# A change to a kernel

A Trainium2 kernel in Tile for eight cores. Each change is traced through the code before it is run; then its result is given, and at the end why.

## The inputs

From the reference program:

~~~python
kernel_name = 'mk_seq_preln_d1_jaxref_r8_300691'
~~~

The reference program's inputs, by name, type and shape, before any split over the cores:

~~~text
L0_attn_x: bfloat16 [16, 256, 128]
L0_attn_W_qkv: bfloat16 [128, 384]
L0_attn_ln_gamma: bfloat16 [8]
L0_attn_ln_beta: bfloat16 [8]
L0_attn_W_proj: bfloat16 [128, 128]
L0_attn_b_proj: bfloat16 [128]
L0_ffn_Wqkv: bfloat16 [6, 128, 3072]
L0_ffn_q_scale: bfloat16 [6, 64]
L0_ffn_k_scale: bfloat16 [6, 64]
L0_ffn_Wo: bfloat16 [6, 1024, 128]
L0_ffn_ln_g: bfloat16 [6, 128]
L0_ffn_ln_b: bfloat16 [6, 128]
L0_ffn_W1: bfloat16 [6, 128, 682]
L0_ffn_b1: bfloat16 [6, 682]
L0_ffn_W2: bfloat16 [6, 341, 128]
L0_ffn_b2: bfloat16 [6, 128]
~~~

## The kernel

This version passes the check below. Parts that the changes do not touch are left out, as marked.

~~~python
# ... lines 1 to 4 stand in the diff
BF = mybir.dt.bfloat16
F32 = mybir.dt.float32
A = mybir.AluOpType
F = mybir.ActivationFunctionType
# ... lines 9 to 16 stand in the diff
def input_shard_spec():
    return {"L0_attn_x": (("core_a", "core_b", "hbm"), None, None)}
def _tables():
    half = np.arange(0, 64, 2, dtype=np.float64)
    inv_freq = 1.0 / 10000.0 ** (half / 64)
    t = np.arange(T, dtype=np.float64)
    ang = inv_freq[:, None] * t[None, :]
    base = (half + 0.4 * 64) / (1.4 * 64)
    power = (t - T // 2) / 16
    sc = base[:, None] ** power[None, :]
    c = np.cos(ang)
    tn = np.sin(ang) / c
    perm = np.arange(T).reshape(2, 4, 32).transpose(0, 2, 1).reshape(-1)
    ctab = np.stack([c * sc, (c / sc)[:, perm]], 1) * 1024.0
    ctab = np.tile(ctab, (4, 1, 1)).reshape(128, 2 * T)
    tk = tn[:, perm]
    ttab = np.tile(np.stack([tn, -tn, tk, -tk], 1), (4, 1, 1)).reshape(128, 4 * T)
    p = np.arange(128)
    ident = np.eye(128)
    bd8 = (p[:, None] // 8 == p[None, :] // 8) / 8.0
    j = np.arange(32)
    oneh = (j[None, :] % 4 == p[:, None] // 32) * 1.0
    a = np.arange(32)
    own = np.where(a[None, :] >= p[:, None] % 32, 0.0, -1e30)
    nxt = np.where(a[None, :] <= p[:, None] % 32, 0.0, -1e30)
    mask = np.concatenate([own, nxt], 1)
    hm = np.stack([((p // 8) % 4 == cc) * 1.0 for cc in range(4)], 1)
    onesc = np.stack([np.tile(((np.arange(32) // 8) == cc) * 1.0, (128, 1)) for cc in range(4)], 1).reshape(128, 128)
    parts = dict(ident=ident, hm=hm, bd8=bd8, onesc=onesc, oneh=oneh, mask=mask, ctab=ctab, ttab=ttab)
    off, o = {}, 0
    for k, v in parts.items():
        off[k] = (o, v.shape[1])
        o += v.shape[1]
    return np.concatenate([np.asarray(v, np.float32) for v in parts.values()], 1), off
# ... lines 51 to 62 stand in the diff
                 P="sqk", rb="sqq")
    TWO = ("fa", "fb", "ba", "bb", "bc", "xs", "xf", "vk")
# ... lines 65 to 97 stand in the diff
        self.vi = {}
        r = 0
        def put(name, n, src, cols=(0, 128)):
            nonlocal r
            self.vi[name] = r
            g.dma_start(out=vec[r : r + n, cols[0] : cols[1]], in_=src)
            r += n
        self.vi["qs"] = r
        for qk, key in enumerate(("L0_ffn_q_scale", "L0_ffn_k_scale")):
# ... lines 107 to 113 stand in the diff
        put("lnb", 6, ins["L0_ffn_ln_b"][:, :])
        for ag in range(2):
# ... lines 116 to 149 stand in the diff
        self.L = {}
    def setup1(self):
# ... lines 152 to 158 stand in the diff
        nv = self.nv
        ct, dt, a0 = self.tabs
# ... lines 161 to 172 stand in the diff
        for j in range(2):
            nc.vector.tensor_copy(selr[:, :, j], idv[:, :, j, 0:4].rearrange("p c r -> p r c").unsqueeze(3)
                                  .broadcast_to((128, 4, 2, 64)))
        self.c["selb"] = selb[:].rearrange("p a b c -> p (a b c)")
        self.c["selr"] = selr[:].rearrange("p a b c d -> p (a b c d)")
# ... lines 178 to 212 stand in the diff
        self.L[l] = dict(W=W, Wo=Wo, W1=W1, W2=W2)
    def prep_layer(self, l):
        nc = self.nc
# ... lines 216 to 229 stand in the diff
                nc.tensor.matmul(pb[0:k, ag * 3 + c : ag * 3 + c + 1], W1[:, ag * DI + o : ag * DI + o + k],
                                 self.vTb[:, self.vi["lnb"] + l : self.vi["lnb"] + l + 1], start=True, stop=True)
        vi = self.vi["b1_00"] + l
        bv = b1[:].rearrange("p (a c) -> p a c", a=2)
        pbv = pb[:, 0:6].rearrange("p (a c) -> p a c", a=2)
        vv = self.vT[:, vi : vi + 31 : 6].rearrange("p (a c) -> p a c", a=2)
# ... lines 236 to 261 stand in the diff
        va = self.ps()
        nc.tensor.matmul(va[:, 0:T], self.c["ones"], sq[:], start=True, stop=True)
# ... lines 264 to 269 stand in the diff
        else:
            nc.vector.scalar_tensor_tensor(out, xc[:, 0:T], g, rs[:], A.mult, A.mult)
    def attn0(self, b):
        nc, c = self.nc, self.c
        px = self.ps(dt=BF, shape=(128, 1024))
        for t in range(2):
            nc.tensor.transpose(px[:, 128 * t : 128 * t + 128], self.xin[:, 2 * b + t, :], c["ident"])
        xT = self.w(b, "xT", [T], F32)
        nc.vector.tensor_copy(xT[:], px[:, 0:T])
        xb = self.w(b, "xb", [T])
        nc.vector.tensor_copy(xb[:], px[:, 0:T])
        z = self.w(b, "z", [T])
        self.ln(b, xb[:], lambda xc, rs: nc.vector.tensor_tensor(z[:], xc, rs, A.mult))
        yield
        gam = self.v0[:, 0:1]
# ... lines 285 to 291 stand in the diff
            pv = self.ps()
            nc.tensor.matmul(pv[:, 0:T], c["bd8"], sq[:], start=True, stop=True)
            lg = self.w(b, f"q0l{qk}", [T], F32)
            self.act(lg[:], pv[:, 0:T], F.Ln, bias=1e-5)
            rs = self.w(b, f"q0r{qk}", [T], F32)
            self.act(rs[:], lg[:], F.Exp, scale=-0.5)
            q = self.w(b, f"q0n{qk}", [T])
            nc.vector.scalar_tensor_tensor(q[:], pq[:, 0:T], gam, rs[:], A.mult, A.mult)
            qn.append(q)
        q = self.w(b, "q0f", [T])
        nc.vector.tensor_scalar(q[:], qn[0][:], bet, None, A.add)
        km = self.w(b, "k0m", [4, T])
        hmf = self.hmf
        for cc in range(4):
# ... lines 306 to 312 stand in the diff
                    Vm[:, w2, cc].rearrange("p (R k) -> p R k", R=4)[:, :, 8 * cc : 8 * cc + 8],
                    pv[:, 0:128].rearrange("p (R k) -> p R k", R=4)[:, :, 8 * cc : 8 * cc + 8], F.Copy)
        yield
        P = self.w(b, "P", [4, 4, 2, 64])
        for Rp in range(2):
            S = [self.ps("so") for _ in range(2)]
            for cc in range(4):
                for w2 in range(2):
                    for u in range(2):
                        for Ri in range(2):
                            R = 2 * Rp + Ri
                            t0 = 128 * w2 + 64 * u
                            nc.tensor.matmul(S[Ri][64 * u : 64 * u + 64, (cc * 2 + w2) * 64 : (cc * 2 + w2) * 64 + 64],
                                             km[32 * R : 32 * R + 32, cc, t0 : t0 + 64],
                                             q[32 * R : 32 * R + 32, t0 : t0 + 64], start=True, stop=True)
            for Ri in range(2):
                self.act(P[:, 2 * Rp + Ri].rearrange("p a b c -> p (a b c)"), S[Ri][:], F.Exp)
        yield
        O = [self.ps("so") for _ in range(2)]
        for od in range(2):
            for w2 in range(2):
                for cc in range(4):
                    for R in range(4):
                        for u in range(2):
                            col = od * 128 + w2 * 64
                            lh = Vm[64 * u : 64 * u + 64, w2, cc, 32 * R : 32 * R + 32] if od == 0 else \
                                c["onesc"][64 * u : 64 * u + 64, 32 * cc : 32 * cc + 32]
                            nc.tensor.matmul(O[u][32 * R : 32 * R + 32, col : col + 64], lh,
                                             P[64 * u : 64 * u + 64, R, cc, w2, :], start=cc == 0, stop=cc == 3)
        On = self.w(b, "O0n", [2, 2, 64])
        for u in range(2):
            lg = self.w(b, f"o0l{u}", [128], F32)
            self.act(lg[:], O[u][:, 128:256], F.Ln)
            rs = self.w(b, f"o0r{u}", [128], F32)
            self.act(rs[:], lg[:], F.Exp, scale=-1.0)
            nc.vector.tensor_tensor(On[:, :, u], O[u][:, 0:128].rearrange("p (w q) -> p w q", w=2),
                                    rs[:].rearrange("p (w q) -> p w q", w=2), A.mult)
        y = self.ps()
        nc.tensor.matmul(y[:, 0:T], self.Wp0[:], On[:].rearrange("p a b c -> p (a b c)"), start=True, stop=True)
        x1 = self.w(b, "x1", [T], F32)
        bp = self.v0[:, 2:3]
        nc.vector.scalar_tensor_tensor(x1[:], y[:, 0:T], bp, xT[:], A.add, A.add)
        x1b = self.w(b, "x1b", [T])
        nc.vector.scalar_tensor_tensor(x1b[:], y[:, 0:T], bp, xT[:], A.add, A.add)
        yield
# ... lines 358 to 361 left out
        def skew(xc, rs):
            nc.vector.tensor_tensor(xf[0:64, 0:T], xc[0:64, :], rs[0:64, :], A.mult)
            nc.vector.tensor_tensor(xf[64:128, 1 : T + 1], xc[64:128, :], rs[64:128, :], A.mult)
# ... lines 365 to 368 left out
    def layer(self, b, l):
        nc, c = self.nc, self.c
        L = self.L[l]
# ... lines 372 to 374 left out
        raw = [self.w(b, "rawq", [4, 2, T]), self.w(b, "rawk", [4, 2, T])]
# ... lines 376 to 378 left out
        def rawp(qk):
            for g in range(4):
                pq = self.ps("ev")
# ... lines 382 to 387 left out
                eng = nc.vector if qk == 1 else nc.gpsimd
                r2 = raw[qk][:, g].rearrange("p h t -> p (h t)")
                eng.tensor_tensor(sq[qk][:, g].rearrange("p h t -> p (h t)"), r2, r2, A.mult)
        def rmsp(qk):
            with self.hp(200 if qk == 1 else 100):
# ... lines 393 to 400 left out
                self.act(rr[:], lg[:], F.Exp, scale=-0.5)
                for g2 in range(2):
                    pr = self.ps()
                    for gi in range(2):
                        g = 2 * g2 + gi
                        nc.tensor.matmul(pr[:, gi * T : gi * T + T], c["selb"][:, 128 * g : 128 * g + 128], rr[:],
                                         start=True, stop=True)
                    nc.vector.scalar_tensor_tensor(
                        rC[qk][:, 2 * g2 : 2 * g2 + 2], pr[:].rearrange("p (g t) -> p g t", g=2), 1e12 / 1024,
                        c["ctab"][:, qk * T : qk * T + T].unsqueeze(1).broadcast_to((128, 2, T)), A.min, A.mult)
        vq = self.w(b, "vq", [4, 2, T])
        def rotp(qk, G):
            gs = slice(2 * G, 2 * G + 2)
            u = raw[qk]
            v = vq[:, gs] if qk == 0 else self.w(b, "vk", [2, 2, T])[:]
            tt = c["ttab"][:, 2 * T * qk : 2 * T * qk + 2 * T].rearrange("p (h t) -> p h t", h=2)
            if qk == 0 and G == 1:
                for g in (2, 3):
                    nc.gpsimd.tensor_tensor(u[:, g], raw[qk][:, g], rC[qk][:, g].unsqueeze(1).broadcast_to((128, 2, T)), A.mult)
                    nc.gpsimd.tensor_tensor(vq[:, g, ::-1], u[:, g], tt, A.mult)
                return
            nc.vector.tensor_tensor(u[:, gs], raw[qk][:, gs], rC[qk][:, gs].unsqueeze(2).broadcast_to((128, 2, 2, T)), A.mult)
            nc.vector.tensor_tensor(v[:, :, ::-1], u[:, gs], tt.unsqueeze(1).broadcast_to((128, 2, 2, T)), A.mult)
            if qk == 1:
                nc.vector.tensor_tensor(kr[:, gs], u[:, gs], v, A.add)
                for r in range(4):
                    nc.sync.dma_start(
                        out=self.kbd[b][32 * r : 32 * r + 32, gs, :, :, r].rearrange("p g h w t -> p (g h w) t"),
                        in_=kr[32 * r : 32 * r + 32, gs].rearrange("p g h (w t) -> p (g h w) t", w=2))
        rawp(1)
        yield
        rawp(0)
        yield
        rmsp(1)
        yield
        V = self.w(b, "V", [8, 4, 64])
        Wv = L["W"][:, 2048:3072].rearrange("p (g r d) -> p r g d", g=4, r=4)
        for w2 in range(4):
            pv = self.ps("ev")
            for wi in range(2):
                w = 2 * w2 + wi
                for r in range(4):
                    nc.tensor.matmul(pv[32 * r : 32 * r + 32, wi * 256 : wi * 256 + 256].rearrange("p (g d) -> p g d", g=4),
                                     xs[:, 32 * w : 32 * w + 32], Wv[:, r], start=True, stop=True)
            self.act(V[:, 2 * w2 : 2 * w2 + 2].rearrange("p w g d -> p (w g d)"), pv[:], F.Copy)
        rotp(1, 0)
        yield
        rotp(1, 1)
        rmsp(0)
        yield
        rotp(0, 0)
        yield
        rotp(0, 1)
        yield
# ... lines 455 to 460 stand in the diff
                for h in range(2):
                    for q in (raw[0], vq):
                        nc.tensor.matmul(S[:, 64 * w : 64 * w + n],
                                         self.kbd[b][:, g, h, w // 4].rearrange("p r (a w) -> p (r a) w", w=4)[:, :, w % 4],
                                         q[:, g, h, 32 * w : 32 * w + n], start=False,
                                         stop=(w == 7 and h == 1 and q is vq), skip_group_check=True)
            self.act(P[:, g].rearrange("p w t -> p (w t)"), S[:], F.Exp, scale=8.0)
            if g == 1:
                yield
        dn = self.ps()
# ... lines 471 to 476 left out
        rec = self.w(b, "rec", [T])
        with self.hp():
            self.act(lg[:], dn[:, 0:T], F.Ln)
            self.act(rec[:], lg[:], F.Exp, scale=-1.0)
        yield
        rb = self.w(b, "rb", [4, 2, T])
        for r in range(4):
            pr = self.ps("ev")
            for j in range(2):
                nc.tensor.matmul(pr[:, j * T : j * T + T], c["selr"][:, 128 * (2 * r + j) : 128 * (2 * r + j) + 128],
                                 rec[:], start=True, stop=True)
            self.act(rb[:, r], pr[:].rearrange("p (j t) -> p j t", j=2), F.Copy)
        On = self.On[b]
        for rp in range(2):
            O = [self.ps("so") for _ in range(2)]
            for j in range(2):
                for w in range(8):
                    n = 64 if w < 7 else 32
                    for ri in range(2):
                        for cc in range(2):
                            g, r = 2 * cc + j, 2 * rp + ri
                            nc.tensor.matmul(O[ri][64 * cc : 64 * cc + 64, j * T + 32 * w : j * T + 32 * w + n],
                                             V[32 * r : 32 * r + 32, w, g, :], P[32 * r : 32 * r + 32, g, w, 0:n],
                                             start=w == 0, stop=w == 7, skip_group_check=True)
            for ri in range(2):
                r = 2 * rp + ri
                nc.vector.tensor_tensor(On[:, r, :, 1 : T + 1], O[ri][:].rearrange("p (j t) -> p j t", j=2), rb[:, r], A.mult)
        yield
        y = self.ps()
        WoV = L["Wo"][:].rearrange("p r j n -> p (r j) n")
        for r in range(4):
            for j in range(2):
                for hf in range(2):
                    nc.tensor.matmul(y[64 * hf : 64 * hf + 64, 0 : T + 1], WoV[:, j * 4 + r, 64 * hf : 64 * hf + 64],
                                     On[:, r, j, 1 - hf : 258 - hf], start=(r == 0 and j == 0), stop=(r == 3 and j == 1))
        xs2 = self.w(b, "xs", [T + 1])
        xa = self.w(b, "xa", [T + 1], F32)
        with self.hp():
            nc.vector.tensor_tensor(xs2[:], y[:, 0 : T + 1], self.xf[b][:], A.add)
        nc.vector.tensor_tensor(xa[:], y[:, 0 : T + 1], self.xf[b][:], A.add)
        xn = self.w(b, "xn", [T])
        with self.hp():
            self.ln(b, xs2[:, 0:T], xn[:], self.vT[:, self.vi["lng"] + l : self.vi["lng"] + l + 1])
        yield
        ge = self.w(b, "ge", [3, T])
        hh = self.hh[b]
        pf = []
        with self.hp():
            for ci, (o, k) in enumerate(CH):
# ... lines 526 to 540 stand in the diff
                for hf in range(2):
                    nc.tensor.matmul(y2[64 * hf : 64 * hf + 64, 0 : T + 1], L["W2"][0:k2, ci, 64 * hf : 64 * hf + 64],
                                     hh[0:k2, ci, 1 - hf : 258 - hf], start=ci == 0, stop=ci == 2)
            xsn = self.w(b, "xs", [T + 1])
            nc.vector.tensor_tensor(xsn[:], y2[:, 0 : T + 1], xa[:], A.add)
        xf = self.w(b, "xf", [T + 1], F32)
        nc.vector.tensor_tensor(xf[:], y2[:, 0 : T + 1], xa[:], A.add)
        self.xf[b], self.xs[b] = xf, xsn
        yield
    def fin(self, b):
        nc = self.nc
        xo = self.w(b, "xo", [T])
        xf, x1 = self.xf[b], self.x1[b]
        nc.vector.tensor_tensor(xo[0:64, :], xf[0:64, 0:T], x1[0:64, :], A.add)
        nc.vector.tensor_tensor(xo[64:128, :], xf[64:128, 1 : T + 1], x1[64:128, :], A.add)
        for t in range(2):
            pt = self.ps(dt=BF, shape=(128, 1024))
            nc.tensor.transpose(pt[:, 0:128], xo[:, t::2], self.c["ident"])
            nc.vector.tensor_copy(self.mine[:, b, t], pt[:, 0:128])
        yield
    def stream(self, b):
        at = self.attn0(b)
        with self.hp(400 if b == 0 else 0):
            next(at)
        if b == 0:
            self.setup1()
        yield
        with self.hp(400 if b == 0 else 0):
            next(at)
        yield
        if b == 0:
            self.setup2()
            self.load_layer(0)
            with self.hp(400):
                next(at)
            yield
            self.setup3()
            with self.hp(400):
                next(at)
# ... lines 580 to 596 stand in the diff
    def run(self):
# ... lines 598 to 625 stand in the diff
                              in_=every.rearrange("p r (b f) -> p r b f", b=2))
def kernel(tc: tile.TileContext, ins: dict, outs: list) -> None:
    K(tc, ins, outs).run()
~~~

## The check

Each version is built for the chip and then run in the instruction-level simulator with its race detector on. The run must end, and the outputs must be finite and agree with the reference within bounds. A version can fail by a data race, a semaphore race, a deadlock, NaN or inf, wrong values, a read of memory that it has not written, or a refusal by the build. The simulator fills memory that was never written with NaN and refuses most reads of bytes that still belong to an earlier tile. Tile gives a tile its slot at its first write; tiles of one tag take their slots in the order in which the code first writes them, while other ready work may be reordered; a deadlock over slots is found when the kernel is built. The race detector takes semaphore waits and drains, with what follows from them, as order. Queue order serves between TensorE's matmuls and transposes, except in the row-tile case below; on another engine it does not order a compute instruction's write after an earlier compute instruction's read, whatever the distance. It also counts as data races, when nothing orders them, two engines on one PSUM bank and 32-partition quadrant, reads included; two matmuls from different row tiles of one tiling mode into one bank and quadrant; and two Pool instructions in which different Q7 cores both read or both write the same 16 partitions, the cores being counted from each operand's start partition. A wait on an engine's compute instruction covers its earlier compute instructions. Most reads of SBUF or PSUM bytes last written under another tensor's name are refused, padding included.

## Change 1, to the kernel above

~~~diff
--- before.py
+++ after.py
@@ -1,4 +1,4 @@
-import math
+from contextlib import nullcontext
 import numpy as np
 import concourse.tile as tile
 from concourse import mybir
@@ -9,8 +9,8 @@
 LNEXP = "natural_log_exp_and_others"
 GELU = "gelu_and_others"
 DEPTH = 6
-OFFSET = 1
-PAUSE = 6
+BIAS = 18.0
+PSUM = {"ev": 2, "so": 3, "ho": 1, "tr": 2}
 T = 256
 DI = 341
 CH = ((0, 128), (128, 128), (256, 85))
@@ -51,12 +51,327 @@
 def _npbf(x):
     import ml_dtypes
     return x.astype(ml_dtypes.bfloat16)
+LN_FUNCS = (F.Ln, F.Exp)
+BW = {"SP": 0.05, "ACT": 0.05, "POOL": 0.5}
+def _side(t):
+    out, cur = [], None
+    for tok in t.replace("(", " ( ").replace(")", " ) ").split():
+        if tok == "(":
+            cur = []
+        elif tok == ")":
+            out.append(cur)
+            cur = None
+        elif cur is not None:
+            cur.append(tok)
+        else:
+            out.append([tok])
+    return out
+def _rearrange(arr, pat, **sizes):
+    lhs, rhs = (_side(t) for t in pat.split("->"))
+    dims = []
+    for grp, n in zip(lhs, arr.shape):
+        known = 1
+        for x in grp:
+            known *= sizes.get(x, 1)
+        for x in grp:
+            if x not in sizes:
+                sizes[x] = n // known
+        dims += grp
+    arr = arr.reshape([sizes[x] for x in dims])
+    order = [x for grp in rhs for x in grp]
+    arr = arr.transpose([dims.index(x) for x in order])
+    return arr.reshape([int(np.prod([sizes[x] for x in grp])) for grp in rhs])
+class View:
+    def __init__(self, tile_, arr, ops):
+        self.tile, self.arr, self.ops = tile_, arr, ops
+    @property
+    def shape(self):
+        return self.arr.shape
+    def __getitem__(self, i):
+        return View(self.tile, self.arr[i], self.ops + [lambda v: v[i]])
+    def rearrange(self, p, **k):
+        return View(self.tile, _rearrange(self.arr, p, **k), self.ops + [lambda v: v.rearrange(p, **k)])
+    def unsqueeze(self, i):
+        return View(self.tile, np.expand_dims(self.arr, i), self.ops + [lambda v: v.unsqueeze(i)])
+    def broadcast_to(self, sh):
+        return View(self.tile, np.broadcast_to(self.arr, sh), self.ops + [lambda v: v.broadcast_to(sh)])
+    def bitcast(self, dt):
+        return View(self.tile, self.arr[:, ::2], self.ops + [lambda v: v.bitcast(dt)])
+    def real(self):
+        v = self.tile.get()
+        for f in self.ops:
+            v = f(v)
+        return v
+class Lazy:
+    def __init__(self, make, shape, dtype, name):
+        self.make, self.shape, self.dtype, self.name, self.t = make, list(shape), dtype, name, None
+        self.arr = np.arange(int(np.prod(shape)), dtype=np.int32).reshape(self.shape)
+        self.row = int(np.prod(self.shape[1:]))
+    def __getitem__(self, i):
+        return View(self, self.arr[i], [lambda v: v[i]])
+    def get(self):
+        if self.t is None:
+            self.t = self.make()
+        return self.t
+class Op:
+    __slots__ = ("eng", "fn", "dur", "preds", "succs", "npred", "ready", "prio", "start", "end", "tab", "mark", "bias",
+                 "alloc", "mode", "dma", "idx", "tiles")
+class Rec:
+    def __init__(self, nc):
+        self.nc = nc
+        self.ops, self.acc = [], {}
+        self.psum, self.rot, self.tag_of = {}, {}, {}
+        self.mark, self.bias = None, 0.0
+        for name, eng in (("vector", "DVE"), ("scalar", "ACT"), ("tensor", "PE"), ("gpsimd", "POOL"), ("sync", "SP")):
+            setattr(self, name, Eng(self, eng, getattr(nc, name)))
+    def tile(self, t, tag, bufs, psum):
+        name = t.name
+        if psum:
+            self.psum[name] = tag
+        else:
+            self.rot.setdefault((tag, bufs), []).append(name)
+    @staticmethod
+    def region(v):
+        a = v.arr
+        f = a[0] % v.tile.row
+        return v.tile.name, int(a.flat[0]) // v.tile.row, int(a[-1].flat[0]) // v.tile.row + 1, int(f.min()), int(f.max()) + 1
+    def add(self, eng, obj, m, a, k):
+        aps = [x for x in list(a) + list(k.values()) if isinstance(x, View)]
+        out = k["out"] if "out" in k else a[0]
+        op = Op()
+        op.idx, op.eng, op.mark, op.bias = len(self.ops), eng, self.mark, self.bias
+        self.mark = None
+        real = lambda x: x.real() if isinstance(x, View) else x
+        op.fn = lambda: getattr(obj, m)(*[real(x) for x in a], **{n: real(x) for n, x in k.items()})
+        op.preds, op.succs, op.tiles = {}, [], set()
+        op.tab = op.alloc = op.mode = op.dma = None
+        free = int(np.prod(out.shape[1:]))
+        isps = lambda x: x.tile.name in self.psum
+        anyps = any(isps(x) for x in aps)
+        if m == "dma_start":
+            op.dur = BW[eng]
+            n = int(np.prod(out.shape)) * 2
+            op.dma = n / 180e3 if "kbd" in out.tile.name else n / 330e3
+        elif eng == "PE":
+            kk, mm = a[1].shape[0], a[1].shape[-1]
+            q = lambda v: 32 if v <= 32 else 64 if v <= 64 else 128
+            op.mode = (q(kk), q(mm))
+            op.dur = max(0.026, free / 2400 + 0.003)
+        elif eng == "ACT":
+            op.dur = (0.051 if isps(a[1]) else 0.092) + free / 1200
+            if any(isinstance(k.get(x), View) for x in ("bias", "scale")):
+                op.dur += 0.093
+            f = a[2]
+            op.tab = "G" if f == F.Gelu else "L" if f in LN_FUNCS else None
+        elif eng == "DVE":
+            bf = all(x.tile.dtype == BF for x in aps) and not anyps
+            sp = 1.0
+            if bf and m == "tensor_tensor":
+                sp = 2.0
+            elif bf and m in ("tensor_copy", "tensor_scalar", "memset"):
+                sp = 4.0
+            elif m == "reciprocal":
+                sp = 0.125
+            op.dur = 0.065 + free / 960 / sp
+        else:
+            op.dur = 0.03 + free / 1200 if m == "memset" else 0.09 + 2 * free / 1000
+        for x in aps:
+            wr = x is out
+            name, p0, p1, f0, f1 = self.region(x)
+            op.tiles.add(name)
+            lst = self.acc.setdefault(name, [])
+            for (q0, q1, g0, g1, o, w) in lst:
+                if (wr or w) and o is not op and p0 < q1 and q0 < p1 and (
+                        (f0 < g1 and g0 < f1) or (wr and w and name in self.psum)):
+                    self.edge(o, op, raw=w)
+            lst.append((p0, p1, f0, f1, op, wr))
+            if name in self.psum and len(lst) == 1:
+                op.alloc = name
+            elif name in self.psum and lst[0][4] is not op:
+                self.edge(lst[0][4], op, raw=False)
+        self.ops.append(op)
+        return op
+    def edge(self, a, b, raw=True):
+        if a.dma is not None:
+            lat = ("d", 0)
+        elif a.eng == b.eng:
+            lat = 0.0 if a.eng == "PE" or not raw else 0.13
+        else:
+            lat = 0.18
+        cur = b.preds.get(a.idx)
+        if cur is None or (isinstance(cur, float) and (isinstance(lat, tuple) or lat > cur)):
+            b.preds[a.idx] = lat
+    def schedule(self):
+        ops = self.ops
+        for (tag, bufs), names in self.rot.items():
+            for i in range(bufs, len(names)):
+                prev = self.acc.get(names[i - bufs], [])
+                nxt = self.acc.get(names[i], [])
+                if not nxt:
+                    continue
+                for x in prev:
+                    for y in nxt:
+                        if x[4] is not y[4] and (y[5] or y is nxt[0]):
+                            self.edge(x[4], y[4], raw=False)
+        for o, nx in zip(ops, ops[1:]):
+            o.succs = []
+            if o.mark == "mask":
+                for p, lat in nx.preds.items():
+                    if p != o.idx:
+                        o.preds.setdefault(p, lat)
+        ops[-1].succs = []
+        for o in ops:
+            o.npred = len(o.preds)
+            for p, lat in o.preds.items():
+                ops[p].succs.append((o, lat))
+        full = lambda o, lat: (2.3 + o.dma) if isinstance(lat, tuple) else lat
+        indeg = [o.npred for o in ops]
+        order = [o for o in ops if o.npred == 0]
+        for o in order:
+            for s2, _ in o.succs:
+                indeg[s2.idx] -= 1
+                if indeg[s2.idx] == 0:
+                    order.append(s2)
+        assert len(order) == len(ops)
+        for o in reversed(order):
+            o.prio = o.dur + max([full(o, lat) + s2.prio for s2, lat in o.succs], default=0.0)
+        for o in ops:
+            o.prio += o.bias
+            o.ready = 0.0
+        left = {}
+        for o in ops:
+            for t in o.tiles:
+                if t in self.psum:
+                    left[t] = left.get(t, 0) + 1
+        slots = {tag: [0.0] * n for tag, n in PSUM.items()}
+        tend = {}
+        avail = {e: [] for e in ("DVE", "ACT", "PE", "POOL", "SP")}
+        free = {e: 0.0 for e in avail}
+        for o in ops:
+            if o.npred == 0:
+                avail[o.eng].append(o)
+        rem = [o.npred for o in ops]
+        table, gleft, dmafree = "L", 0, 1.0
+        lastmode = None
+        out = []
+        n = 0
+        INF = 1e18
+        while n < len(ops):
+            best = None
+            for e, lst in avail.items():
+                t_e, cand = INF, None
+                for o in lst:
+                    r = o.ready
+                    if o.alloc is not None:
+                        sl = slots[self.psum[o.alloc]]
+                        r = max(r, min(sl)) if sl else INF
+                    if o.tab is not None and table == "G" and o.tab == "L":
+                        r = INF
+                    if table == "G" and o.alloc is not None and o.mark != "pf" and self.psum[o.alloc] == "so":
+                        r = INF
+                    if o.tab == "G" and table == "L":
+                        r = max(r, free[e]) + 1.28
+                    r = max(r, free[e])
+                    if r < t_e - 0.03 or (cand is not None and r < t_e + 0.03 and o.prio > cand.prio):
+                        t_e, cand = min(r, t_e) if cand is not None and r >= t_e else r, o
+                if cand is not None and (best is None or t_e < best[0]):
+                    best = (t_e, e)
+            assert best is not None and best[0] < INF, "no runnable op"
+            t_e, e = best
+            cand, cr = None, 0
+            for o in avail[e]:
+                r = o.ready
+                if o.alloc is not None:
+                    sl = slots[self.psum[o.alloc]]
+                    r = max(r, min(sl)) if sl else INF
+                if o.tab == "L" and table == "G":
+                    r = INF
+                if table == "G" and o.alloc is not None and o.mark != "pf" and self.psum[o.alloc] == "so":
+                    r = INF
+                if r <= t_e + 0.03 and (cand is None or o.prio > cand.prio) and not (o.tab == "G" and table == "L" and False):
+                    cand, cr = o, r
+            if cand is None:
+                for o in avail[e]:
+                    if o.tab == "G" and table == "L":
+                        cand, cr = o, o.ready
+            o = cand
+            avail[e].remove(o)
+            start = max(free[e], cr)
+            if o.tab == "G" and table == "L":
+                out.append((start, len(out), "G"))
+                start = max(start, free[e]) + 1.28
+                table, gleft = "G", 3
+            d = o.dur
+            if e == "PE":
+                if lastmode is not None and lastmode != o.mode:
+                    d += 0.1
+                lastmode = o.mode
+            o.start, o.end = start, start + d
+            out.append((start, len(out), o))
+            if o.tab == "G":
+                gleft -= 1
+                if gleft == 0:
+                    out.append((o.end, len(out), "L"))
+                    table = "L"
+                    o_end2 = o.end + 1.28
+                else:
+                    o_end2 = o.end
+            elif o.mark == "pregelu" and slots["so"]:
+                out.append((o.end, len(out), "G"))
+                table, gleft = "G", 3
+                o_end2 = o.end + 1.28
+            else:
+                o_end2 = o.end
+            free[e] = o_end2
+            n += 1
+            done = o.end
+            if o.dma is not None:
+                st = max(o.end + 1.3, dmafree)
+                dmafree = st + o.dma
+                done = dmafree + 0.9
+            if o.alloc is not None:
+                sl = slots[self.psum[o.alloc]]
+                sl.remove(min(sl))
+            for t in o.tiles:
+                if t in self.psum:
+                    left[t] -= 1
+                    tend[t] = max(tend.get(t, 0.0), done)
+                    if left[t] == 0:
+                        slots[self.psum[t]].append(tend[t] + 0.18)
+            for s2, lat in o.succs:
+                s2.ready = max(s2.ready, done + (0.0 if isinstance(lat, tuple) else lat))
+                rem[s2.idx] -= 1
+                if rem[s2.idx] == 0:
+                    avail[s2.eng].append(s2)
+        out.sort(key=lambda x: (x[0], x[1]))
+        return [x[2] for x in out], max(o.end for o in ops)
+    def emit(self, tc):
+        order, est = self.schedule()
+        self.est = est
+        with tc.manual_schedule():
+            self.nc.scalar.preload_act_table_set(LNEXP)
+            for o in order:
+                if o == "G":
+                    self.nc.scalar.preload_act_table_set(GELU)
+                elif o == "L":
+                    self.nc.scalar.preload_act_table_set(LNEXP)
+                else:
+                    o.fn()
+class Eng:
+    def __init__(self, rec, eng, obj):
+        self._r, self._e, self._o = rec, eng, obj
+    def __getattr__(self, m):
+        return lambda *a, **k: self._r.add(self._e, self._o, m, a, k)
 class K:
     def __init__(self, tc, ins, outs):
-        self.tc, self.nc, self.ins, self.outs = tc, tc.nc, ins, outs
-    def ps(self, tag="ms", shape=(128, 512), dt=F32):
+        self.tc, self.ins, self.outs = tc, ins, outs
+        self.nc = Rec(tc.nc)
+    def ps(self, tag="tr", shape=(128, 512), dt=F32):
         self.n = getattr(self, "n", 0) + 1
-        return self.pp.tile(list(shape), dt, name=f"ps{self.n}", tag=tag, bufs=2 if tag == "ev" else 3)
+        nm = f"ps{self.n}"
+        t = Lazy(lambda: self.pp.tile(list(shape), dt, name=nm, tag=tag, bufs=PSUM[tag]), shape, dt, nm)
+        self.nc.tile(t, tag, PSUM[tag], True)
+        return t
     SHARE = dict(q0l0="fa", q0l1="fa", q0r0="fb", q0r1="fb", lnlg="fa", lnrs="fb", lk="fa", lq="fa", dlg="fa",
                  o0l0="fa", o0l1="fa", o0r0="fb", o0r1="fb", lnsq="ba", q0s0="ba", q0s1="ba", q0n0="bb", q0n1="bb",
                  xb="bc", z="bd", x1b="bc", q0f="bd2", xn="bc", O0n="bd", xo="bc", xn0="fb",
@@ -65,33 +380,42 @@
     def w(self, b, name, shape, dt=BF):
         self.n = getattr(self, "n", 0) + 1
         tag = self.SHARE.get(name, name)
-        return self.wp.tile([128] + list(shape), dt, name=f"{name}_{b}_{self.n}", tag=f"{tag}_{b}",
-                            bufs=2 if tag in self.TWO else 1)
-    def hp(self, n=200):
-        return self.tc.high_priority(offset=n)
+        bufs = 2 if tag in self.TWO else 1
+        sh, nm = [128] + list(shape), f"{name}_{b}_{self.n}"
+        t = Lazy(lambda: self.wp.tile(sh, dt, name=nm, tag=f"{tag}_{b}", bufs=bufs), sh, dt, nm)
+        self.nc.tile(t, f"{tag}_{b}", bufs, False)
+        return t
+    def lt(self, shape, dt, name, tag):
+        t = Lazy(lambda: self.lp.tile(list(shape), dt, name=name, tag=tag), shape, dt, name)
+        self.nc.tile(t, "lp" + tag, 2, False)
+        return t
+    def tile(self, shape, dt, name):
+        return Lazy(lambda: self.cp.tile(list(shape), dt, name=name), shape, dt, name)
+    def hp(self, n=0):
+        return nullcontext()
     def setup(self):
         nc, ins = self.nc, self.ins
         cp = self.cp
         tab, off = _tables()
-        dt = nc.inline_tensor(_npbf(tab), name="ctables")
+        dt = nc.nc.inline_tensor(_npbf(tab), name="ctables")
         x = ins["L0_attn_x"]
         g = nc.gpsimd
-        self.xin = cp.tile([128, 4, 128], BF, name="xin")
-        vec0 = cp.tile([32, 128], BF, name="vec0")
-        vec = cp.tile([96, 128], BF, name="vec")
+        self.xin = self.tile([128, 4, 128], BF, name="xin")
+        vec0 = self.tile([32, 128], BF, name="vec0")
+        vec = self.tile([96, 128], BF, name="vec")
         nc.vector.memset(vec0[:], 0.0)
         nc.vector.memset(vec[:], 0.0)
         nc.sync.dma_start(out=self.xin[:], in_=x[:, :, :].rearrange("b (t p) c -> p (b t) c", p=128))
-        ct = cp.tile([128, tab.shape[1]], BF, name="ct")
+        ct = self.tile([128, tab.shape[1]], BF, name="ct")
         a0 = off["oneh"][0]
         nc.scalar.dma_start(out=ct[:, 0:a0], in_=dt[:, 0:a0])
-        self.W0 = cp.tile([128, 384], BF, name="W0")
+        self.W0 = self.tile([128, 384], BF, name="W0")
         nc.sync.dma_start(out=self.W0[:], in_=ins["L0_attn_W_qkv"][:, :])
         for r, key in enumerate(("L0_attn_ln_gamma", "L0_attn_ln_beta")):
             nc.scalar.dma_start(out=vec0[r : r + 1, :].rearrange("o (h d) -> o h d", d=8),
                                 in_=ins[key][:].unsqueeze(0).unsqueeze(0).broadcast_to((1, 16, 8)))
         nc.scalar.dma_start(out=vec0[2:3, :], in_=ins["L0_attn_b_proj"][:].unsqueeze(0))
-        self.Wp0 = cp.tile([128, 128], BF, name="Wp0")
+        self.Wp0 = self.tile([128, 128], BF, name="Wp0")
         nc.sync.dma_start(out=self.Wp0[:], in_=ins["L0_attn_W_proj"][:, :])
         self.c = {k: ct[:, o : o + n] for k, (o, n) in off.items()}
         self.tabs = (ct, dt, a0)
@@ -107,7 +431,7 @@
             g.dma_start(out=vec[r : r + 12, :].rearrange("a (q p) -> a q p", q=4),
                         in_=ins[key][:, :].rearrange("l (h p) -> (l h) p", h=2).unsqueeze(1).broadcast_to((12, 4, 32)))
             r += 12
-        qsb = cp.tile([128, 2, 6, 64], BF, name="qsb")
+        qsb = self.tile([128, 2, 6, 64], BF, name="qsb")
         for qk, key in enumerate(("L0_ffn_q_scale", "L0_ffn_k_scale")):
             g.dma_start(out=qsb[:, qk], in_=ins[key][:, :].unsqueeze(0).broadcast_to((128, 6, 64)))
         put("lng", 6, ins["L0_ffn_ln_g"][:, :])
@@ -116,34 +440,34 @@
             for c, (o, n) in enumerate(CH):
                 put(f"b1_{ag}{c}", 6, ins["L0_ffn_b1"][:, ag * DI + o : ag * DI + o + n], (0, n))
         self.vec, self.nv, self.qraw, self.vec0 = vec, r, qsb, vec0
-        cen = cp.tile([128, 128], BF, name="cen")
-        ones = cp.tile([128, 128], BF, name="ones")
+        cen = self.tile([128, 128], BF, name="cen")
+        ones = self.tile([128, 128], BF, name="ones")
         nc.vector.memset(ones[:], 1.0 / 128)
         nc.vector.tensor_scalar(cen[:], self.c["ident"], 1.0 / 128, None, A.subtract)
         self.c["cen"], self.c["ones"], self.c["seld"] = cen[:], ones[:], self.c["oneh"]
-        W0c = cp.tile([128, 2, 16, 8], BF, name="W0c")
+        W0c = self.tile([128, 2, 16, 8], BF, name="W0c")
         self.W0c = W0c
         src = self.W0[:, 0:256].rearrange("p (h d) -> p h d", d=8)
-        s0 = cp.tile([128, 32], F32, name="s0")
+        s0 = self.tile([128, 32], F32, name="s0")
         nc.vector.tensor_reduce(s0[:], src, axis=mybir.AxisListType.X, op=A.add)
         nc.vector.tensor_scalar(s0[:], s0[:], 0.125, None, A.mult)
         nc.vector.tensor_tensor(W0c[:].rearrange("p a h d -> p (a h) d"), src,
                                 s0[:].unsqueeze(2).broadcast_to((128, 32, 8)), A.subtract)
-        self.hmf = cp.tile([128, 4], F32, name="hmf")
+        self.hmf = self.tile([128, 4], F32, name="hmf")
         nc.vector.tensor_copy(self.hmf[:], self.c["hm"])
         self.kbd, self.Vm, self.On, self.hh, self.acc = [], [], [], [], []
         for b in range(2):
-            vm = cp.tile([128, 2, 4, 128], BF, name=f"Vm{b}")
+            vm = self.tile([128, 2, 4, 128], BF, name=f"Vm{b}")
             g.memset(vm[:].rearrange("p a b c -> p (a b c)").bitcast(F32), 0.0)
             self.Vm.append(vm)
         for b in range(2):
-            kb = cp.tile([128, 4, 2, 2, 4, 128], BF, name=f"kbd{b}")
+            kb = self.tile([128, 4, 2, 2, 4, 128], BF, name=f"kbd{b}")
             g.memset(kb[:].rearrange("p a b c d e -> p (a b c d e)").bitcast(F32), 0.0)
             self.kbd.append(kb)
-            on = cp.tile([128, 4, 2, 258], BF, name=f"On{b}")
+            on = self.tile([128, 4, 2, 258], BF, name=f"On{b}")
             g.memset(on[:, :, :, ::257], 0.0)
             self.On.append(on)
-            hh = cp.tile([128, 3, 258], BF, name=f"hh{b}")
+            hh = self.tile([128, 3, 258], BF, name=f"hh{b}")
             g.memset(hh[:, :, ::257], 0.0)
             g.memset(hh[64:96, 2, 1:257], 1.0)
             self.hh.append(hh)
@@ -152,7 +476,7 @@
         nc, cp = self.nc, self.cp
         pv = self.ps()
         nc.tensor.matmul(pv[:, 0:32], self.vec0[:], self.c["ident"][0:32, 0:32], start=True, stop=True)
-        self.v0 = cp.tile([128, 4], F32, name="v0")
+        self.v0 = self.tile([128, 4], F32, name="v0")
         nc.vector.tensor_copy(self.v0[:], pv[:, 0:4])
     def setup2(self):
         nc, cp = self.nc, self.cp
@@ -161,12 +485,12 @@
         nc.sync.dma_start(out=ct[:, a0:], in_=dt[:, a0:])
         pv = self.ps()
         nc.tensor.matmul(pv[:, 0:nv], self.vec[0:nv, :], self.c["ident"][0:nv, 0:nv], start=True, stop=True)
-        self.vT = cp.tile([128, nv], F32, name="vT")
+        self.vT = self.tile([128, nv], F32, name="vT")
         nc.vector.tensor_copy(self.vT[:], pv[:, 0:nv])
-        self.vTb = cp.tile([128, nv], BF, name="vTb")
+        self.vTb = self.tile([128, nv], BF, name="vTb")
         nc.vector.tensor_copy(self.vTb[:], pv[:, 0:nv])
-        selb = cp.tile([128, 4, 4, 32], BF, name="selb")
-        selr = cp.tile([128, 4, 2, 2, 64], BF, name="selr")
+        selb = self.tile([128, 4, 4, 32], BF, name="selb")
+        selr = self.tile([128, 4, 2, 2, 64], BF, name="selr")
         idv = self.c["ident"].rearrange("p (c j x) -> p c j x", c=2, j=2)
         nc.vector.tensor_copy(selb[:], self.c["ident"].rearrange("p (g x) -> p g x", g=4)[:, :, 0:4].unsqueeze(3)
                               .broadcast_to((128, 4, 4, 32)))
@@ -178,35 +502,35 @@
     def setup3(self):
         nc, cp = self.nc, self.cp
         q0 = self.vi["qs"]
-        qv = cp.tile([128, 24], F32, name="qv")
-        t1 = cp.tile([128, 24], F32, name="t1")
+        qv = self.tile([128, 24], F32, name="qv")
+        t1 = self.tile([128, 24], F32, name="t1")
         nc.vector.tensor_tensor(t1[:], self.vT[:, q0 : q0 + 24], self.vT[:, q0 : q0 + 24], A.mult)
         nc.vector.tensor_scalar(t1[:], t1[:], 1e-24, 2e-12, A.is_lt, A.mult)
         nc.vector.tensor_tensor(qv[:], self.vT[:, q0 : q0 + 24], t1[:], A.add)
         nc.vector.scalar_tensor_tensor(qv[:], qv[:], 2.0**-20, qv[:], A.mult, A.mult)
-        inv = cp.tile([128, 24], F32, name="inv")
+        inv = self.tile([128, 24], F32, name="inv")
         nc.vector.reciprocal(inv[:], qv[:])
-        self.wsel = cp.tile([128, 24, 32], BF, name="wsel")
+        self.wsel = self.tile([128, 24, 32], BF, name="wsel")
         nc.vector.tensor_tensor(self.wsel[:], self.c["oneh"].unsqueeze(1).broadcast_to((128, 24, 32)),
                                 inv[:].unsqueeze(2).broadcast_to((128, 24, 32)), A.mult)
-        t2 = cp.tile([128, 768], F32, name="t2")
+        t2 = self.tile([128, 768], F32, name="t2")
         qf = self.qraw[:].rearrange("p a b c -> p (a b c)")
         nc.vector.tensor_tensor(t2[:], qf, qf, A.mult)
         nc.vector.tensor_scalar(t2[:], t2[:], 1e-24, 2e-12, A.is_lt, A.mult)
-        self.qsb = cp.tile([128, 2, 6, 2, 32], BF, name="qsbc")
+        self.qsb = self.tile([128, 2, 6, 2, 32], BF, name="qsbc")
         nc.vector.tensor_tensor(self.qsb[:].rearrange("p a b c d -> p (a b c d)"), qf, t2[:], A.add)
     def load_layer(self, l):
         nc, ins = self.nc, self.ins
         n = lambda s: f"{s}{l}"
-        W = self.lp.tile([128, 3072], BF, name=n("W"), tag="W")
+        W = self.lt([128, 3072], BF, n("W"), "W")
         nc.sync.dma_start(out=W[:], in_=ins["L0_ffn_Wqkv"][l, :, :])
-        Wo = self.lp.tile([128, 4, 2, 128], BF, name=n("Wo"), tag="Wo")
+        Wo = self.lt([128, 4, 2, 128], BF, n("Wo"), "Wo")
         src = ins["L0_ffn_Wo"][l, :, :].rearrange("(c jr d) n -> c d jr n", c=2, jr=8, d=64)
         for c in range(2):
             nc.sync.dma_start(out=Wo[64 * c : 64 * c + 64].rearrange("p r j n -> p (r j) n"), in_=src[c])
-        W1 = self.lp.tile([128, 2 * DI], BF, name=n("W1"), tag="W1")
+        W1 = self.lt([128, 2 * DI], BF, n("W1"), "W1")
         nc.sync.dma_start(out=W1[:], in_=ins["L0_ffn_W1"][l, :, :])
-        W2 = self.lp.tile([128, 3, 128], BF, name=n("W2"), tag="W2")
+        W2 = self.lt([128, 3, 128], BF, n("W2"), "W2")
         nc.sync.dma_start(out=W2[:, 0:2], in_=ins["L0_ffn_W2"][l, 0:256, :].rearrange("(c p) n -> p c n", c=2))
         nc.sync.dma_start(out=W2[0:85, 2], in_=ins["L0_ffn_W2"][l, 256:341, :])
         nc.sync.dma_start(out=W2[85:86, 2], in_=ins["L0_ffn_b2"][l : l + 1, :])
@@ -216,14 +540,14 @@
         n = lambda s: f"{s}{l}"
         L = self.L[l]
         W, W1 = L["W"], L["W1"]
-        Ws = self.lp.tile([128, 2, 4, 2, 4, 32], BF, name=n("Ws"), tag="Ws")
+        Ws = self.lt([128, 2, 4, 2, 4, 32], BF, n("Ws"), "Ws")
         for qk in (1, 0):
             for h in range(2):
                 nc.gpsimd.tensor_tensor(
                     Ws[:, qk, :, h],
                     W[:, qk * 1024 : qk * 1024 + 1024].rearrange("p (g r h d) -> p g r h d", g=4, r=4, h=2)[:, :, :, h],
                     self.qsb[:, qk, l, h].unsqueeze(1).unsqueeze(1).broadcast_to((128, 4, 4, 32)), A.mult)
-        b1 = self.lp.tile([128, 6], F32, name=n("b1e"), tag="b1e")
+        b1 = self.lt([128, 6], F32, n("b1e"), "b1e")
         pb = self.ps()
         for ag in range(2):
             for c, (o, k) in enumerate(CH):
@@ -236,26 +560,11 @@
         nc.vector.tensor_tensor(bv[:, :, 0:2], pbv[:, :, 0:2], vv[:, :, 0:2], A.add)
         nc.vector.tensor_tensor(bv[0:85, :, 2], pbv[0:85, :, 2], vv[0:85, :, 2], A.add)
         L["Ws"], L["b1"] = Ws, b1
-    def dep(self, a, b):
-        self.tc.add_manual_dep(a.ins, b.ins.name,
-                               mybir.DependencyInfo(mybir.DependencyClass.NoSync, mybir.DependencyReason.DATA),
-                               reason="act table order")
     def act(self, out, in_, f, **kw):
-        i = self.nc.scalar.activation(out, in_, f, **kw)
-        if f in (F.Ln, F.Exp, F.Gelu):
-            self.dep(i, self.tab)
-            self.users.append(i)
-        return i
-    def table(self, name):
-        i = self.nc.scalar.preload_act_table_set(name)
-        for u in self.users:
-            self.dep(i, u)
-        if self.tab is not None:
-            self.dep(i, self.tab)
-        self.tab, self.users = i, []
+        return self.nc.scalar.activation(out, in_, f, **kw)
     def ln(self, b, xb, out, g=None):
         nc = self.nc
-        xc = self.ps()
+        xc = self.ps("ho")
         nc.tensor.matmul(xc[:, 0:T], self.c["cen"], xb, start=True, stop=True)
         sq = self.w(b, "lnsq", [T])
         self.act(sq[:], xc[:, 0:T], F.Square)
@@ -264,6 +573,8 @@
         lg = self.w(b, "lnlg", [T], F32)
         self.act(lg[:], va[:, 0:T], F.Ln, bias=1e-5)
         rs = self.w(b, "lnrs", [T], F32)
+        if g is not None:
+            nc.mark = "pregelu"
         self.act(rs[:], lg[:], F.Exp, scale=-0.5)
         if g is None:
             out(xc[:, 0:T], rs[:])
@@ -285,7 +596,7 @@
         bet = self.v0[:, 1:2]
         qn = []
         for qk in range(2):
-            pq = self.ps()
+            pq = self.ps("so")
             nc.tensor.matmul(pq[:, 0:T], self.W0c[:, qk].rearrange("p h d -> p (h d)"), z[:], start=True, stop=True)
             sq = self.w(b, f"q0s{qk}", [T])
             self.act(sq[:], pq[:, 0:T], F.Square)
@@ -306,7 +617,7 @@
             nc.vector.tensor_scalar(km[:, cc], qn[1][:], bet, hmf[:, cc : cc + 1], A.add, A.mult)
         Vm = self.Vm[b]
         for w2 in range(2):
-            pv = self.ps()
+            pv = self.ps("ev")
             nc.tensor.matmul(pv[:, 0:128], z[:, 128 * w2 : 128 * w2 + 128], self.W0[:, 256:384], start=True, stop=True)
             for cc in range(4):
                 nc.scalar.activation(
@@ -455,6 +766,7 @@
         P = self.w(b, "P", [4, 8, 64])
         for g in range(4):
             S = self.ps("so")
+            nc.mark = "mask"
             nc.tensor.matmul(S[:].rearrange("p (w t) -> p w t", w=8), c["ident"], c["mask"].unsqueeze(1).broadcast_to((128, 8, 64)), start=True, stop=False, skip_group_check=True)
             for w in range(8):
                 n = 64 if w < 7 else 32
@@ -526,15 +838,13 @@
                 p = self.ps("so")
                 pf.append(p)
                 for ag in (1, 0):
+                    nc.mark = "pf"
                     nc.tensor.matmul(p[0:k, ag * T : ag * T + T], L["W1"][:, ag * DI + o : ag * DI + o + k], xn[:],
                                      start=True, stop=True)
             for ci, (o, k) in enumerate(CH):
-                if ci == 0:
-                    self.table(GELU)
                 self.act(ge[0:k, ci], pf[ci][0:k, T : 2 * T], F.Gelu, bias=L["b1"][0:k, 3 + ci : 4 + ci])
                 nc.vector.scalar_tensor_tensor(hh[0:k, ci, 1 : T + 1], pf[ci][0:k, 0:T], L["b1"][0:k, ci : ci + 1],
                                                ge[0:k, ci], A.add, A.mult)
-            self.table(LNEXP)
             y2 = self.ps()
             for ci, (o, k) in enumerate(CH):
                 k2 = 86 if ci == 2 else k
@@ -580,17 +890,11 @@
             self.prep_layer(0)
             yield
         yield from at
-        if b == 1:
-            for _ in range(PAUSE):
-                yield
         for l in range(DEPTH):
             it = self.layer(b, l)
             for i, _ in enumerate(it):
-                if b == 1 and l + 1 < DEPTH and i == 1:
+                if b == 0 and l + 1 < DEPTH and i == 9:
                     self.load_layer(l + 1)
-                if b == 0 and l + 1 < DEPTH and i == 9:
-                    if l + 1 not in self.L:
-                        self.load_layer(l + 1)
                     self.prep_layer(l + 1)
                 yield
         yield from self.fin(b)
@@ -598,28 +902,19 @@
         tc, nc = self.tc, self.nc
         with tc.sbuf_pool(name="cp", bufs=1) as self.cp, tc.sbuf_pool(name="lp", bufs=2) as self.lp, \
                 tc.sbuf_pool(name="wp", bufs=1) as self.wp, tc.psum_pool(name="pp", bufs=6) as self.pp:
-            self.mine = self.cp.tile([128, 2, 2, 128], BF, name="mine")
-            self.tab, self.users = None, []
-            self.table(LNEXP)
+            self.mine = self.tile([128, 2, 2, 128], BF, name="mine")
             self.setup()
             self.x1, self.xf, self.xs = [None, None], [None, None], [None, None]
-            s = [self.stream(0), self.stream(1)]
-            done = [False, False]
-            i = 0
-            while not all(done):
-                for b in range(2):
-                    if b == 1 and i < OFFSET:
-                        continue
-                    if not done[b]:
-                        try:
-                            next(s[b])
-                        except StopIteration:
-                            done[b] = True
-                i += 1
-            every = self.kbd[0][:, 0:2].rearrange("p g h w r t -> p (g h w r t)").rearrange("p (r f) -> p r f", r=8)
+            for b in range(2):
+                nc.bias = BIAS if b == 0 else 0.0
+                for _ in self.stream(b):
+                    pass
+            nc.emit(tc)
+            nc = nc.nc
+            every = self.kbd[0][:, 0:2].real().rearrange("p g h w r t -> p (g h w r t)").rearrange("p (r f) -> p r f", r=8)
             with tc.collective(replica_groups=[list(range(8))], shared_outs=[every], sems=1) as cc:
                 (recv,) = cc.sems
-                cc.remote_dma_broadcast_einops(every, self.mine[:].rearrange("p b t c -> p (b t c)"), remote_sem=recv,
+                cc.remote_dma_broadcast_einops(every, self.mine[:].real().rearrange("p b t c -> p (b t c)"), remote_sem=recv,
                                                repeat="R p f -> S p R f")
                 cc.wait_inc(recv, 16, acquire=[every])
             nc.sync.dma_start(out=self.outs[0][:, :, :].rearrange("(r b) (p t) c -> p r b (t c)", b=2, t=2),
~~~

### Trace

1. The diff, hunk by hunk.
- Imports and constants: `math` goes, `nullcontext` comes. `PSUM = {"ev": 2, "so": 3, "ho": 1, "tr": 2}` replaces the `ms`/`so`/`ev` split.
- New classes `View`, `Lazy`, `Op`, `Rec`, `Eng`: engine calls are recorded, ordered by a list scheduler in Python, and replayed under `tc.manual_schedule()`.
- `ps`, `w`, `lt`, `tile`: all tiles become `Lazy`; `hp` becomes a null context.
- `setup` to `prep_layer`: same tiles and shapes through `Lazy`; `inline_tensor` goes to the real object.
- `act`, `dep`, `table`: manual table edges go; the scheduler places table loads.
- `ln` takes tag `ho` and mark `pregelu`; `attn0` takes `so` and `ev`; marks `mask` and `pf` appear.
- `stream`, `run`: stream 0 is recorded whole, then stream 1; `load_layer` runs only for b = 0 at i == 9.

2. PSUM space. A bank is 2 KiB per partition and there are 8, as the Trainium skill says on its PSUM page. Before: `ms` 3 + `so` 3 + `ev` 2 = 8. After: 2+3+1+2 = 8. `(128, 512)` fp32 and `(128, 1024)` bf16 are one bank each. This closes. SBUF tags, shapes and buffer counts in `wp` and `lp` are the former ones.

3. Do tiles of `cp` collide, as they are now all created in one lambda? In the former code `kb = cp.tile(..., name=f"kbd{b}")` ran twice in a one-buffer pool with both alive, so slots there must go by `name=`; the lambda passes `name=name`, and the names `Vm0`, `Vm1`, `kbd0`, ... are distinct. Closed.

4. Does recording resolve each operand correctly? `View.__getitem__`, `rearrange`, `unsqueeze`, `broadcast_to` and `bitcast` each act on an index array and queue the same operation for the real tile. For `"p (c j x) -> p c j x", c=2, j=2`, `known` is 4 and x = 128//4 = 32, which is right. `"p g h (w t) -> p (g h w) t", w=2` gives t = 128. Sources from `ins` and `dt` stay real, and `real` passes them through. `tensor_reduce(s0[:], src, axis=..., op=...)` has its output at `a[0]`. Plain attributes such as `self.nv` are integers. No bad operand is seen.

5. Are dependencies complete? `region` takes partitions from the first and last row and a min-to-max interval in the row, which overestimates strided views. One exception: `bitcast` keeps `self.arr[:, ::2]`, so a memset of a 1024-element row is recorded as 0 to 1023, missing element 1023. Can a reader or writer touch only that element? The `Vm` activation covers a strided interval from `8 * cc` through three further blocks of 32; the `kbd` DMA covers whole `gs` blocks. Both overlap the recorded memset, so the edge exists. Closed. Hardware waits do not come from `Rec`; Tile derives them from the replayed order, so `Rec` must keep producers before consumers and readers before overwriters.

6. Is replay order a topological order? `start = max(free[e], cr)` with `cr >= o.ready`, and `ready` is at least the predecessor's `end`, later than its `start` since each duration is positive. `out.sort(key=lambda x: (x[0], x[1]))` therefore puts each producer first. A DMA's `done` adds more. Thus the lazy `make()` for a tile runs at its first recorded write. No read precedes it.

7. Accumulation order. The zero region is bank by quadrant (the Trainium skill's PSUM page), so a moved `start=True` could wipe a partial sum. `(wr and w and name in self.psum)` links any two writes of one PSUM tile with overlapping partitions, whatever the columns. In the layer's `O[ri]`, for cc = 0: j=0,w=0 starts, w=1..7 add, then j=1,w=0 starts; the chain holds all of these in code order. For attn0's `O[u]`, quadrant R, each od and w2 runs cc 0..3 before the next start. `S` has `start=True` only on the mask matmul, linked to the rest by write order. Closed.

8. Row tiles into one bank. `S[Ri]` receives only row tile R = 2·Rp+Ri; `O[u]` only rows 64u; `O[ri]` only rows 32r. A slot is re-used only after readers of the old tile, which wait on its matmuls. No new PE conflict.

9. PSUM slots: can replay ask for more than exist? An allocating op needs `min(sl)`, and a slot returns at `tend[t] + 0.18` only when `left[t]` is 0. Hence every access of the former owner starts before the new owner's first write and is replayed earlier. At most 3 `so`, 2 `ev`, 2 `tr` and 1 `ho` are live. With slots from a free pool, Tile finds one each time. Non-first accesses are also held behind the first by `self.edge(lst[0][4], op, raw=False)`.

10. SBUF slots. For two buffers, every access of tile i−2 precedes writes to tile i through `self.rot`. If i+1 were first written before i, i−1 is already finished and i−2 plus i+1 is two; i then waits for i−2. For `W`, W2 waits on all accesses of W0, stream 1's included, because `acc` is complete when `schedule` runs. Does this make a cycle? Stream 1's layer 0 needs W0, `Ws0` and the setup, nothing from stream 0's layer 2. None.

11. Can the list scheduler itself stop at `"no runnable op"`? While the table is "G", Ln and Exp are blocked, as are `so` allocations other than `pf`. Entry at `pregelu` requires `slots["so"]` non-empty, so one bank is available. pf0 takes it, Gelu and the `hh` op free it, then pf1, pf2; three Gelus bring "L" back. After the marked Exp, the stream's own chain needs `xn` from `ho` and no new `tr` bank; `L["W1"]` and `L["b1"]`, the latter through `prep_layer`'s `pb`, are likely ready by then. If no `so` bank is free, the table stays "L", S and O drain, and the first ready Gelu switches.

12. Hold-and-wait elsewhere: `y` may hold a `tr` bank while later O tiles form; these need `so` and `ev` only. `xc` holds `ho` and needs one `tr` for `va`. The layer's pair O[0]/O[1] and attn0's pair S[0]/S[1] are independent. `dn` may hold `tr` before all of P is made, and `pr` for g2 = 1 also needs `tr`. Both streams would have to take `dn` before that `pr`; both `pr` groups need only the same `rr` and are ready well before the first S and Exp. Lines of `dn` are left out. A jam looks improbable.

13. Table order. "G" after the pregelu Exp is stamped `o.end`, and the next ACT op starts at least 1.28 later; "L" likewise after the third Gelu. Sorting keeps these between the right activations. A Gelu met in "L" stamps "G" 1.28 before itself and after the previous op's start. Correct sets follow; Square and Copy have no `tab`. The Trainium skill's ScalarE page names copy as filler in every set but not Square; before the change nothing held Square out of the Gelu period either, as `dep` covered only Ln, Exp and Gelu.

14. Setup order and shared data. Stream 0 records `setup1..3` and each `load_layer`/`prep_layer` before stream 1 is recorded, so stream 1 finds `self.v0` and `self.L[l]` with `Ws`. The late DMA into `ct[:, a0:]` is recorded before the layers read `mask` and `ctab`. At l = 4, i = 9 loads layer 5; the guard stops layer 6.

15. The tail. `every` and `mine` become real tiles after `emit`; both have been created by then. All kbd[0] users are already traced, so the collective sees the same accesses as before. `math` has no use in any printed line; some lines are left out.

16. Weighing. The riskiest new access is the first write into a reused PSUM bank under a hand-made order; `slots[self.psum[t]].append(tend[t] + 0.18)` guarded by `left[t] == 0`, together with `self.edge(lst[0][4], op, raw=False)`, closes it, provided Tile hands out any free slot. Remaining doubt is over manual scheduling itself and an unlucky slot order, which would show as a deadlock at build. The forecast is that the version passes.

Verdict before the run: it passes the check (chance of passing: 77 in 100).

### Result

The version passed the check.

## Why change 1 passed

A near version deadlocked:

~~~text
concourse.bass_interp.DeadlockException: Deadlock detected!
Tile ps32_300 (needed by I-301, InstMatmult from kernel.py::145) is waiting for a slot of tag 'so' of pool 'pp' (bufs=3); all of that tag's slots are held by ps29_286, ps30_288, ps31_297.
If the tiles on a line above must be live at the same time, raise bufs= for their tag or give some of them another tag.
Core 0, ins I-302, InstMatmult from kernel.py::145 deadlocked waiting for instruction I-301, InstMatmult from kernel.py::145 to start in instruction I-302
Core 0, ins I-303, InstMatmult from kernel.py::145 deadlocked waiting for instruction I-302, InstMatmult from kernel.py::145 to start in instruction I-303
[cut]
~~~

From that version to this one:

~~~diff
--- before.py
+++ after.py
@@ -11,5 +11,5 @@
 DEPTH = 6
 BIAS = 18.0
-PSUM = {"ev": 2, "so": 3, "ms": 3}
+PSUM = {"ev": 2, "so": 3, "ho": 1, "tr": 2}
 T = 256
 DI = 341
@@ -182,9 +182,12 @@
             lst = self.acc.setdefault(name, [])
             for (q0, q1, g0, g1, o, w) in lst:
-                if (wr or w) and o is not op and p0 < q1 and q0 < p1 and f0 < g1 and g0 < f1:
+                if (wr or w) and o is not op and p0 < q1 and q0 < p1 and (
+                        (f0 < g1 and g0 < f1) or (wr and w and name in self.psum)):
                     self.edge(o, op, raw=w)
             lst.append((p0, p1, f0, f1, op, wr))
             if name in self.psum and len(lst) == 1:
                 op.alloc = name
+            elif name in self.psum and lst[0][4] is not op:
+                self.edge(lst[0][4], op, raw=False)
         self.ops.append(op)
         return op
@@ -364,5 +367,5 @@
         self.tc, self.ins, self.outs = tc, ins, outs
         self.nc = Rec(tc.nc)
-    def ps(self, tag="ms", shape=(128, 512), dt=F32):
+    def ps(self, tag="tr", shape=(128, 512), dt=F32):
         self.n = getattr(self, "n", 0) + 1
         nm = f"ps{self.n}"
@@ -562,5 +565,5 @@
     def ln(self, b, xb, out, g=None):
         nc = self.nc
-        xc = self.ps()
+        xc = self.ps("ho")
         nc.tensor.matmul(xc[:, 0:T], self.c["cen"], xb, start=True, stop=True)
         sq = self.w(b, "lnsq", [T])
@@ -594,5 +597,5 @@
         qn = []
         for qk in range(2):
-            pq = self.ps()
+            pq = self.ps("so")
             nc.tensor.matmul(pq[:, 0:T], self.W0c[:, qk].rearrange("p h d -> p (h d)"), z[:], start=True, stop=True)
             sq = self.w(b, f"q0s{qk}", [T])
@@ -615,5 +618,5 @@
         Vm = self.Vm[b]
         for w2 in range(2):
-            pv = self.ps()
+            pv = self.ps("ev")
             nc.tensor.matmul(pv[:, 0:128], z[:, 128 * w2 : 128 * w2 + 128], self.W0[:, 256:384], start=True, stop=True)
             for cc in range(4):
~~~

The easiest place to break was a PSUM tile's first replayed write. `Rec` gates a tile on a free slot only through `op.alloc`, set on the first recorded access (`len(lst) == 1`), while the real tile takes its slot at whichever write is replayed first.

Counting `self.n`, which both `ps` and `w` raise, ps29 to ps32 are the four `S` tiles of stream 0's `attn0` (`P` takes 28). They share three `so` banks. Each tile's 16 matmuls write disjoint columns or partitions, so the near version's overlap test gave no edges among them. A later matmul of ps32 (likely I-301; the message does not say which) could be placed with no slot check while ps29 to ps31 still had matmuls to come. Their slots are freed by the Exp reads, which need matmuls queued behind I-301; the message, which is cut, prints only that I-302 waits for I-301 and I-303 for I-302.

Here `self.edge(lst[0][4], op, raw=False)` puts every access behind the gated one, and `left[t] == 0` releases a slot only after the last. The deciding rule, slot at first write, is the check's, and the message agrees.

The same hunk's `(wr and w and name in self.psum)` also orders writes sharing partitions, which keeps a moved `start=True` from clearing another column group's has_written bits; wrong sums without it are likely, not run.

On a chip. No chip run of this version is shown, and a pass in the simulator leaves that open.

The trace in hindsight. Step 9 decided it: slots return only at `left[t]` 0, and "Non-first accesses are also held behind the first" names the exact line the near version lacked. Step 7 covers the other half of that hunk. Step 6's "Thus the lazy `make()` for a tile runs at its first recorded write" is false as drawn. A topological order only puts `make()` at the first replayed access, which for a tile with independent writes, such as the SBUF tile `P`, need not be the first recorded one. For attn0's `S`, filled by independent matmuls to disjoint regions, it holds only through the edge of step 9, and the near version failed for want of that edge. Two details are also too wide, without harm to their conclusions: step 5's "covers whole `gs` blocks", since each DMA writes only the slots of one `r`, and step 1's "only", since `self.load_layer(0)` still runs before the layer loop.

Step 3 inferred slot naming from the passing code. Step 12 rested on left-out lines around `dn` and called a jam improbable; step 15 could not see every use of `math`. The pass settles these for this build, along with step 16's doubt over manual scheduling. Step 13's point about Square and table sets is settled for the simulator only.

To carry over. When a hand-written scheduler replays Tile instructions and checks for a free slot only at a tile's first recorded access, check that every other access is ordered behind that one, above all for PSUM tiles filled by independent matmuls to disjoint regions.
